# A change to a kernel

A Trainium2 kernel in raw Bass. Each change is traced through the code before it is run; then its result is given, and at the end why.

## The inputs

From the reference program:

~~~python
kernel_name = 'mk_seq_preln_d1_jaxref_r8_3629d3'
~~~

The reference program's inputs, by name, type and shape:

~~~text
L0_attn_x: float32 [8, 512, 128]
L0_attn_norm_w: float32 [128]
L0_attn_W_in: float32 [512, 128]
L0_attn_conv_w: float32 [256, 1, 4]
L0_attn_conv_b: float32 [256]
L0_attn_W_dt: float32 [256, 256]
L0_attn_b_dt: float32 [256]
L0_attn_W_B: float32 [16, 256]
L0_attn_W_C: float32 [16, 256]
L0_attn_A_log: float32 [256, 16]
L0_attn_D_param: float32 [256]
L0_attn_W_out: float32 [128, 256]
L0_attn_residual_scale: float32 []
L0_ffn_Wg: float32 [128, 16]
L0_ffn_w1: float32 [16, 128, 512]
L0_ffn_w2: float32 [16, 512, 128]
~~~

## The kernel

This version passes the check below. Parts that the changes do not touch are left out, as marked.

~~~python
from contextlib import ExitStack
import concourse.bass as bass
from concourse import mybir
ALU = mybir.AluOpType
ACT = mybir.ActivationFunctionType
AX_X = mybir.AxisListType.X
F32 = mybir.dt.float32
BF16 = mybir.dt.bfloat16
I32 = mybir.dt.int32
P = 128
SEG = 10
SLOT = SEG + 1
SPW = 6
HALF = 3
WIN = SPW * SEG
COLS = WIN + 1
TAPS = 4
GRID = WIN + TAPS
# ... lines 19 to 23 left out
def at_least(eng, sem, n):
    if isinstance(n, int) and n <= 0:
        return
    eng.wait_ge(sem, n)
def mamba_moe(nc, x, norm_w, W_in, conv_w, conv_b, W_dt, b_dt, W_B, W_C, A_log, D_param, W_out,
              residual_scale, Wg, w1, w2, out):
    B, T, DM = x.shape
    DI, NST = A_log.shape
    E, _, F = w1.shape
    H = DI // P
    RH = NST * B
    ROWS = H * RH
    NSEG = (T + SEG - 1) // SEG
    NWIN = (NSEG + SPW - 1) // SPW
    TILES = B * GRID // P
    TOK = B * T
    NT = TOK // P
    CAP = (TOK + E - 1) // E
    FC = F // P
    CT = CAP // P
    assert DM == P and TILES * P == 512 and CAP == 256 and NWIN == 9 and B * SEG * H == 160
    BS = B * SEG
    GRAN = [(0, 82), (82, 128), (128, 210), (210, ROWS)]
    NG = len(GRAN)
    SQROW = 208
    CP0 = 10
# ... lines 50 to 55 stand in the diff
        def sem(name):
            return ctx.enter_context(nc.semaphore(name))
        def dram(name, shape):
            return nc.dram_tensor(name, shape, F32, kind="Internal").ap()
        b_d = dram("b_d", (NWIN, SPW, NST, BS))
        c_d = dram("c_d", (NWIN, SPW, NP, BS))
        cdg_d = dram("cdg_d", (2, SPW, PARTS * CP0, CP0, BS))
        b0_d = dram("b0_d", (NST, B))
        xx_d = dram("xx_d", (NWIN, P, TILES * DM))
        rows_d = dram("rows_d", (TOK, 2 * DM))
        lg_d = dram("lg_d", (TOK, E))
        outr = out.rearrange("b t d -> (b t) d")
        ident = sb("ident", [P, P])
        sel = sb("sel", [P, B, B])
        ones_w = sb("ones_w", [P, P])
# ... lines 71 to 77 stand in the diff
        asc = sb("asc", [P, H, NST])
        nw = sb("nw", [P, 1])
        rs = sb("rs", [P, 1])
        wg_s = sb("wg_s", [P, E])
        eps2 = sb("eps2", [P, 2, TILES])
        eps_ln = eps2[:, 0, :]
        ones4 = sb("ones4", [P, TILES])
        minus4 = sb("minus4", [P, TILES])
        nmean2 = sb("nmean2", [P, TILES])
        nbias2 = sb("nbias2", [P, TILES])
        guard8 = sb("guard8", [B, 1])
        neghalf_e = sb("neghalf_e", [P, TILES])
        spb = sb("spb", [P, 1])
        sgb = sb("sgb", [P, 1])
# ... lines 92 to 118 left out
        thx = sb("thx", [P, H, B * COLS])
        xc = sb("xc", [P, 3, H, B * COLS])
        sgn = sb("sgn", [P, 2, H, B * COLS])
        dtb = sb("dtb", [P, 2, H, B * COLS])
        u = sb("u", [P, 2, H, B * COLS])
        bsb = sb("bsb", [P, SPW, B, SEG])
        b0b = sb("b0b", [P, NST, B])
        cs = sb("cs", [NST, PARTS, SPW * BS])
# ... lines 127 to 133 left out
        YB, PA, PB = 5, 6, 7
# ... lines 135 to 138 left out
            return t[:, hf, :].rearrange("p (b c) -> p b c", b=B)
        def rows(t, r):
            return t[:, r, :].rearrange("p (r c) -> p r c", c=SLOT)
        def bank(k):
            return ps[:, k, :]
        def bankc(k):
            return ps[:, k, 0:B * COLS]
        def upper_half(t):
            return t.bitcast(BF16).rearrange("p (c two) -> p c two", two=2)[:, :, 1]
        def region(G):
            if G % 2:
                return ps[:, 2, :]
            return ps[:, 0:2, :].rearrange("p k c -> p (k c)")
        zrow = z[:].rearrange("p (r b t) -> p r b t", r=H * NST, b=B)
# ... lines 153 to 159 stand in the diff
        ld_cd = [sem(f"ld_cd{r}") for r in range(2)]; st_cz = sem("st_cz"); st_cd = sem("st_cd")
        st_b = sem("st_b"); st_c = sem("st_c"); st_b0 = sem("st_b0"); st_xx = sem("st_xx")
        st_x1 = sem("st_x1"); st_lg = sem("st_lg")
        const_pool = sem("const_pool"); const_dve = sem("const_dve"); asc_s = sem("asc_s")
        taps_a = sem("taps_a"); taps_v = sem("taps_v"); wtr_done = sem("wtr_done"); nwh_s = sem("nwh_s")
        w_x0 = sem("w_x0"); w_x1 = sem("w_x1"); w_rest = sem("w_rest"); w_out = sem("w_out")
        ln_first = sem("ln_first"); tanh_first = sem("tanh_first")
# ... lines 167 to 173 stand in the diff
        cs_ready = sem("cs_ready"); cs_split = sem("cs_split"); bsb_ready = sem("bsb_ready"); b0_ready = sem("b0_ready")
        u_done = sem("u_done")
        tanh_done = sem("tanh_done")
        exp_done = sem("exp_done"); bm_done = sem("bm_done"); gscan = sem("gscan")
        sq_done = sem("sq_done"); nrm_done = sem("nrm_done")
        s8_ready = sem("s8_ready"); fac_done = sem("fac_done")
        nrt_done = sem("nrt_done"); rec_done = sem("rec_done")
        h0_ready = sem("h0_ready"); cb_done = sem("cb_done"); cm_done = sem("cm_done"); cp_done = sem("cp_done")
        y_done = sem("y_done"); yg_done = sem("yg_done"); pre_done = sem("pre_done")
        op_done = sem("op_done"); x1_done = sem("x1_done"); st2_done = sem("st2_done")
# ... lines 184 to 190 stand in the diff
        assert LAST_STEPS == 2
        last_done = sem("last_done"); cp_last = sem("cp_last")
        def steps(S):
            return LAST_STEPS if S == LS else SEG
        def residual(o):
            return (xx, xnb) if o == NWIN - 1 else (xxr, h2b)
        def place_of(S):
            return S // SPW, S % SPW
        dAf = scr[:]
        hf_ = h[:].rearrange("p r c -> p (r c)")
        NS = E * CT
        def take(area, start, *shape):
            n = 1
# ... lines 204 to 298 left out
        def pool_tail(pool):
# ... lines 300 to 314 left out
            pool.tensor_tensor(idw[:, :, 1, :], ohhi, place.unsqueeze(2).to_broadcast([P, NT, NS]), ALU.mult).then_inc(places_in, 1)
# ... lines 316 to 325 left out
        def act_tail(act):
# ... lines 327 to 329 left out
            act.activation(idw[:, :, 0, :], ohhi, ACT.Identity, scale=part1).then_inc(hi_ready, 1)
            act.wait_ge(ex_done, 1)
            for k in range(LOACT):
                ins = act.activation(dist[:, k, :], iol, ACT.Square, scale=-1.0, bias=lo[:, NT - LOACT + k:NT - LOACT + k + 1])
# ... lines 334 to 374 left out
        def dve_tail(dve):
# ... lines 376 to 386 left out
            dve.tensor_scalar(iot, iol[:, 0:NS], float(-NS), None, ALU.add)
            dve.tensor_scalar(iom, iol[:, 0:E], float(-E), None, ALU.add)
# ... lines 389 to 392 left out
            dve.tensor_tensor(v3(em), v3(lga), mx.unsqueeze(2).to_broadcast([P, NT, E]), ALU.subtract).then_inc(em_ready, 1)
            dve.wait_ge(em_ready, 1)
            step(dve.scalar_tensor_tensor(out=v3(cand), in0=v3(em), scalar=0.0, in1=iom.unsqueeze(1).to_broadcast([P, NT, E]),
                                          op0=ALU.is_equal, op1=ALU.mult))
            step(dve.tensor_reduce(im, v3(cand), AX_X, ALU.min))
            step(dve.tensor_tensor(e3(ohe), iom.unsqueeze(2).to_broadcast([P, E, NT]),
                                   im.unsqueeze(1).to_broadcast([P, E, NT]), ALU.is_equal))
            step(dve.tensor_tensor_scan(cum, keep, ohe, 0.0, ALU.mult, ALU.add))
            dve.tensor_copy(tot, e3(cum)[:, :, NT - 1]).then_inc(tot_ready, 1)
            dve.wait_ge(pre_mm, 1)
            dve.tensor_scalar(totp, ps[:, PRE, 0:E], -1.0, None, ALU.add).then_inc(pre_read, 1)
            dve.wait_ge(pre_read, 1)
            step(dve.tensor_tensor(e3(cand), e3(cum), totp.unsqueeze(2).to_broadcast([P, E, NT]), ALU.add))
            step(dve.tensor_tensor(cum, cand, ohe, ALU.mult))
            step(dve.tensor_reduce(loc, cum.rearrange("p (e k) -> p k e", k=NT), AX_X, ALU.add))
            step(dve.tensor_scalar(upper, loc, float(P), None, ALU.is_ge))
            dve.scalar_tensor_tensor(out=tile_no, in0=im, scalar=float(CT), in1=upper, op0=ALU.mult, op1=ALU.add)
            step(dve.scalar_tensor_tensor(out=lo, in0=upper, scalar=float(-P), in1=loc, op0=ALU.mult, op1=ALU.add))
            dve.tensor_tensor(ohhi, iot.unsqueeze(1).to_broadcast([P, NT, NS]),
                              tile_no.unsqueeze(2).to_broadcast([P, NT, NS]), ALU.is_equal).then_inc(hi_ready, 1)
# ... lines 413 to 415 left out
            step(dve.tensor_reduce(held, ps[:, SLOTS, 0:2 * NS].rearrange("p (f c) -> p c f", c=NS), AX_X, ALU.add))
            dve.tensor_scalar(gidx[:], held, float(-NT), 0.0, ALU.add, ALU.max).then_inc(idx_ready, 1)
            dve.wait_ge(ex_done, 1)
            step(dve.tensor_reduce(se, v3(ex), AX_X, ALU.add))
            step(dve.reciprocal(gw, se))
            for f in range(3):
                step(dve.tensor_copy(gparts[:, f, :], gw))
                if f < 2:
                    step(dve.tensor_tensor(gw, gw, gparts[:, f, :], ALU.subtract))
                dve.tensor_tensor(gtw[:, :, f, :], ohhi, gparts[:, f, :].unsqueeze(2).to_broadcast([P, NT, NS]),
                                  ALU.mult).then_inc(gtw_done, 1)
            step(dve.tensor_scalar(empty, held, 0.5, NO_TOKEN, ALU.is_lt, ALU.mult))
            dve.scalar_tensor_tensor(out=sidx[:], in0=held, scalar=float(-NT), in1=empty,
                                     op0=ALU.add, op1=ALU.add).then_inc(idx_ready, 1)
# ... lines 430 to 434 left out
            def take_out(e, k, before):
# ... lines 436 to 438 left out
                for t in range(CT):
                    ins = dve.scalar_tensor_tensor(out=fin[:, k, t, :], in0=ps[:, 6 + k % 2, t * P:(t + 1) * P],
                                                   scalar=gs[:, bass.ds(CT * e + t, 1)], in1=xxe[:, k, t, :],
                                                   op0=ALU.mult, op1=ALU.add)
# ... lines 443 to 445 left out
            dve.tensor_reduce(gs, ps[:, GATES, 0:3 * NS].rearrange("p (f c) -> p c f", c=NS), AX_X,
                              ALU.add).then_inc(gs_ready, 1)
# ... lines 448 to 541 left out
        def _(sp):
# ... lines 543 to 546 left out
            sp.dma_start(asc[:], A_log.rearrange("(k p) n -> p k n", p=P)).then_inc(ld_small, 16)
            sp.dma_start(rs[:], residual_scale.unsqueeze(0).to_broadcast([P, 1])).then_inc(ld_small, 16)
            sp.dma_start(bdt[:], b_dt.rearrange("(k p) -> p k", p=P), allow_slow_non_contiguous=True).then_inc(ld_small, 16)
            sp.dma_start(dpar[:], D_param.rearrange("(k p) -> p k", p=P), allow_slow_non_contiguous=True).then_inc(ld_small, 16)
            sp.dma_start(z[:, 10 * P:14 * P].rearrange("p (j c) -> p j c", j=H),
                         W_dt.rearrange("(j p) c -> p j c", p=P)).then_inc(ld_wd, 16)
# ... lines 553 to 555 left out
            sp.dma_start(z[:, 16 * P:18 * P], W_out).then_inc(ld_wo, 16)
            sp.dma_start(wg_s[:], Wg).then_inc(ld_wo, 16)
# ... lines 558 to 560 left out
            for q in range(2):
                sp.dma_start(cdg_d[q].rearrange("s k n c -> (s k n c)").rearrange("(p c) -> p c", p=12 * B),
                             cdg[0:12 * B].rearrange("p q c -> p (q c)")[:, 0:SPW * PARTS * CP0 * CP0 * BS // (12 * B)]).then_inc(st_cz, 16)
# ... lines 564 to 570 left out
            def store_c(v):
# ... lines 572 to 574 left out
                at_least(sp, cb_done, 2 * SPW * (v - 1))
# ... lines 576 to 578 left out
                for part in range(PARTS):
                    d = cdg_d[v % 2]
                    d = bass.AP(tensor=d.tensor, offset=d.offset + part * CP0 * CP0 * BS,
                                ap=[[(CP0 + 1) * BS, CP0], [PARTS * CP0 * CP0 * BS, SPW], [1, BS]])
                    sp.dma_start(d, cs[0:CP0, part].rearrange("p (s c) -> p s c", c=BS)).then_inc(st_cd, 16)
# ... lines 584 to 589 left out
            def load_cd(S):
                w, s = place_of(S)
                at_least(sp, cb_done, 2 * (S - 1))
                sp.wait_ge(st_cd, 16 * PARTS * (w + 1))
                sp.dma_start(cdg[0:PARTS * CP0, S % 2, :],
# ... lines 595 to 670 left out
        def _(pool):
            pool.memset(ident[:], 0.0).then_inc(const_pool, 1)
            pool.wait_ge(const_pool, 1)
            pool.affine_select(out=ident[:], in_=ident[:], compare_op=ALU.not_equal, fill=1.0, base=0,
                               pattern=[[-1, P]], channel_multiplier=1).then_inc(const_pool, 1)
            a1, nmean = lnp[:, 4, :], lnp[:, 5, :]
            def ln_pool(v, part):
                if part == 0:
# ... lines 679 to 681 left out
                n = [2 * part]
# ... lines 683 to 686 left out
                if part == 0:
                    step(pool.tensor_tensor(lnp[:, 6:8, :], mv[:, :, 1].unsqueeze(1).to_broadcast([P, 2, TILES]),
                                            eps2[:], ALU.add))
                    step(pool.tensor_tensor(lnp[:, 0, :], lnp[:, 6, :], neghalf_e[:], ALU.pow))
                elif part == 1:
                    step(pool.tensor_tensor(lnp[:, 1, :], lnp[:, 7, :], neghalf_e[:], ALU.pow))
                    step(pool.tensor_tensor(nmean, mv[:, :, 0], minus4[:], ALU.mult))
                else:
                    step(pool.tensor_tensor(lnp[:, 2:4, :], nmean.unsqueeze(1).to_broadcast([P, 2, TILES]),
                                            lnp[:, 0:2, :], ALU.mult))
                    step(pool.tensor_tensor(a1, lnp[:, 0, :], ones4[:], ALU.add))
            def ln_pool_first():
                pool.wait_ge(ln_stat, 1)
                pool.tensor_tensor(lnp[:, 7, :], mv[:, :, 1], eps2[:, 1, :], ALU.add).then_inc(ln_first, 1)
                pool.tensor_tensor(nmean, mv[:, :, 0], minus4[:], ALU.mult).then_inc(ln_first, 1)
# ... lines 702 to 704 left out
                pool.tensor_tensor(lnp[:, 3, :], nmean, lnp[:, 1, :], ALU.mult).then_inc(ln_first, 1)
                pool.tensor_tensor(lnp[:, 6, :], mv[:, :, 1], eps2[:, 0, :], ALU.add).then_inc(ln_first, 1)
# ... lines 707 to 709 left out
                pool.tensor_tensor(lnp[:, 2, :], nmean, lnp[:, 0, :], ALU.mult).then_inc(ln_first, 1)
                pool.tensor_tensor(a1, lnp[:, 0, :], ones4[:], ALU.add).then_inc(ln_first, 1)
            def make_u(v, hf):
                pool.wait_ge(dt_step, 2 * (v + 1))
                pool.wait_ge(xc_ready, 2 * v + hf + 1)
                at_least(pool, bm_done, 4 * SPW * (v - 1))
                pool.tensor_tensor(u[:, v % 2, hf, :], dtb[:, v % 2, hf, :], xc[:, v % 3, hf, :],
                                   ALU.mult).then_inc(u_done, 1)
            def products(S, halves=range(H)):
                w, s = place_of(S)
                pool.wait_ge(u_done, 1 if S == 0 and halves == [0] else H * (w + 1))
                pool.wait_ge(ld_bb[S % RING], 16 * (S // RING + 1))
                at_least(pool, y_done, S - RING + 1)
# ... lines 723 to 725 left out
                for hf in halves:
                    us = cols(u[:, w % 2], hf)[:, :, SEG * s + 1:SEG * s + 1 + SEG]
                    for n0 in (0, nn):
                        o = hr[:, hf * RH + n0 * B:hf * RH + (n0 + nn) * B, 1:SLOT]
                        pool.tensor_tensor(
                            o.rearrange("p (n b) t -> p n b t", b=B),
                            us.unsqueeze(1).to_broadcast([P, nn, B, SEG]),
                            bb[:, S % RING, n0 * BS:(n0 + nn) * BS].rearrange("p (n b t) -> p n b t", b=B, t=SEG),
                            ALU.mult).then_inc(bm_done, 1)
            def c_last(S):
# ... lines 736 to 741 left out
                pool.tensor_tensor(m, m, cc4[:, S % RING, :].rearrange("p (r t) -> p r t", t=SEG)[:, :, 0:n]
                                   .unsqueeze(1).to_broadcast([P, H, NP * B, n]),
                                   ALU.mult).then_inc(cp_last if S == LS else cp_done, 1)
            def split_c(v):
                pool.wait_ge(cs_ready, v + 1)
                at_least(pool, st_cd, 16 * PARTS * v)
                for part in range(1, PARTS):
                    src = cs[:, part - 1]
                    pool.tensor_tensor(cs[:, part], src, upper_half(src), ALU.subtract).then_inc(cs_split, 1)
                    pool.wait_ge(cs_split, 2 * v + part)
            def root(k):
                pool.wait_ge(s8_ready, k + 1)
                pool.tensor_tensor(nrm8[:], s8[:], guard8[:], ALU.add).then_inc(nrt_done, 1)
                pool.wait_ge(nrt_done, k + 1)
                pool.tensor_tensor(fac8[:], nrm8[:], neghalf_e[0:B, 0:1], ALU.pow).then_inc(rec_done, 1)
            def out_pool(o):
                pool.wait_ge(st2_done, o + 1)
                pool.tensor_tensor(ve2[:], mv2[:, :, 1], eps_ln, ALU.add).then_inc(rstd2_done, 1)
                pool.tensor_tensor(nmean2[:], mv2[:, :, 0], minus4[:], ALU.mult).then_inc(rstd2_done, 1)
                pool.wait_ge(rstd2_done, 4 * o + 1)
                pool.tensor_tensor(rstd2[:], ve2[:], neghalf_e[:], ALU.pow).then_inc(rstd2_done, 1)
# ... lines 763 to 768 stand in the diff
            pool.affine_select(out=tri[:], in_=tri[:], compare_op=ALU.is_gt, fill=0.0, base=0,
                               pattern=[[1, P]], channel_multiplier=-1).then_inc(const_pool, 1)
            pool.iota(iota_i[:], [[1, P]], base=0, channel_multiplier=0).then_inc(const_pool, 1)
            pool.iota(sidx[:], [[0, NT]], base=NT, channel_multiplier=NT).then_inc(const_pool, 1)
            for part in range(3):
                ln_pool(1, part)
            split_c(0)
            pool.wait_ge(pre_done, 1 + H)
            make_u(0, 0)
            root(0)
            products(0, [0])
            make_u(0, 1)
            products(0, [1])
# ... lines 782 to 800 left out
                    split_c(v1)
                if s == 4 and v1 < NWIN:
                    make_u(v1, 0)
                if S + 1 < NSEG:
                    products(S + 1, [0])
                    if s == 3 and 0 <= o < NWIN - 2:
                        out_pool(o)
                    products(S + 1, [1])
                    root(S + 1)
            c_last(NSEG - 1)
            out_pool(NWIN - 1)
            pool_tail(pool)
        @block.scalar
        def _(act):
# ... lines 815 to 821 stand in the diff
            ins.then_inc(taps_a, 1)
            act.wait_ge(ld_small, 16 * N_SMALL)
            act.activation(asc[:], asc[:], ACT.Tanh, scale=0.1).then_inc(asc_s, 1)
            act.wait_ge(asc_s, 1)
            act.activation(asc[:], asc[:], ACT.Exp, scale=10.0).then_inc(asc_s, 1)
# ... lines 827 to 835 stand in the diff
                act.copy(xnT[:].rearrange("p b t -> p (b t)"), bank(PA)).then_inc(xnT_ready, 1)
            def decay(G):
                S, g = G // NG, G % NG
                w, s = place_of(S)
                if S == 0 and g < NG - 1:
                    act.wait_ge(tanh_first, g + 1)
                elif S == 0:
                    act.wait_ge(tanh_done, 1)
                elif g == 0:
                    act.wait_ge(tanh_done, 2 * w + (1 if s < HALF else 2))
                at_least(act, gscan, G - 1)
                r0, r1 = GRAN[g]
                n = LAST_STEPS - 1 if S == LS else SEG
                act.activation(region(G)[:, 0:(r1 - r0) * SLOT].rearrange("p (r c) -> p r c", c=SLOT)[:, :, 1:1 + n],
                               zall[:, r0:r1, SEG * s:SEG * s + n], ACT.Exp, scale=16.0).then_inc(exp_done, 1)
            def square_last(S, part):
                act.wait_ge(gscan, NG * S + 3 + part)
                if part == 0:
                    act.wait_ge(nrm_done, S + 1)
                r0, r1 = ((0, SQROW), (SQROW, ROWS))[part]
                act.activation(sqb[:].rearrange("p (b r) -> p r b", b=B)[:, r0 // B:r1 // B, :],
                               rows(h, S % RING)[:, r0:r1, SEG].rearrange("p (r b) -> p r b", b=B),
                               ACT.Square).then_inc(sq_done, 1)
            def norm_x(v):
                act.wait_ge(ln_small, LNK * v)
                at_least(act, xT_done, v)
                for i in range(TILES):
                    ins = act.activation(xnb[:, i, :], xt[:, i, :], ACT.Identity, scale=lnp[:, 1, i:i + 1],
                                         bias=lnp[:, 3, i:i + 1])
                ins.then_inc(xn_ready, 1)
            def add_norm(v):
                at_least(act, st_xx, 16 * v)
                for i in range(TILES):
                    ins = act.activation(xx[:, i, :], xt[:, i, :], ACT.Identity, scale=lnp[:, 4, i:i + 1],
                                         bias=lnp[:, 2, i:i + 1])
# ... lines 871 to 882 stand in the diff
                    at_least(act, yg_done, SPW * (v - 1))
                act.activation(sgn[:, v % 2, hf, :], bankc((PA, PB)[hf]), ACT.Tanh).then_inc(tg_done, 1)
            def half_tanh_dt(v, hf):
                at_least(act, u_done, H * (v - 1))
                act.wait_ge(dt_done, 2 * v + hf + 1)
                act.activation(dtb[:, v % 2, hf, :], bankc((PA, PB)[hf]), ACT.Tanh, scale=0.5,
                               bias=bdt[:, hf:hf + 1]).then_inc(dt_read, 1)
            def evac_bc(v):
                act.wait_ge(bc_done, v + 1)
                at_least(act, st_c, 16 * v)
                at_least(act, st_cd, 16 * PARTS * v)
                at_least(act, cs_split, 2 * v)
                grp = lambda t: t.rearrange("p (b c) -> p b c", b=B)
                act.copy(cs[:, 0].rearrange("p (s b t) -> p b s t", s=SPW, b=B),
                         grp(ps[0:NST, PB, 0:B * COLS])[:, :, 0:WIN]
                         .rearrange("p b (s t) -> p b s t", t=SEG)).then_inc(cs_ready, 1)
                at_least(act, st_b, 16 * v)
                act.copy(bsb[32:32 + NST].rearrange("p s b t -> p b s t"),
                         grp(ps[32:32 + NST, PB, 0:B * COLS])[:, :, 1:COLS]
                         .rearrange("p b (s t) -> p b s t", t=SEG)).then_inc(bsb_ready, 1)
            def log_dt(v):
                act.wait_ge(dt_read, 2 * (v + 1))
                act.activation(dtb[:, v % 2], dtb[:, v % 2], ACT.Ln, scale=-0.5, bias=sgb[:, 0:1]).then_inc(ln_step, 1)
            def clamp_dt(v):
                act.wait_ge(ln_step, v + 1)
                act.activation(dtb[:, v % 2], dtb[:, v % 2], ACT.Tanh, scale=-0.5 / 0.0495,
                               bias=spb[:, 0:1]).then_inc(dt_step, 1)
            def scale_dt(v):
                act.wait_ge(dt_step, 2 * v + 1)
                act.activation(dtb[:, v % 2], dtb[:, v % 2], ACT.Copy, scale=0.0495 / 0.5, bias=0.0505).then_inc(dt_step, 1)
                act.wait_ge(dt_step, 2 * (v + 1))
            def make_h2(o):
# ... lines 915 to 921 left out
                for i in range(TILES):
                    ins = act.activation(nrm2[:, i, :], res[:, i, :], ACT.Identity, scale=rstd2[:, i:i + 1],
                                         bias=nbias2[:, i:i + 1])
                ins.then_inc(h2_ready, 1)
            def evac_h2T(o):
                act.wait_ge(h2T_done, o + 1)
                at_least(act, lg_done, o)
                act.copy(h2T[:].rearrange("p i m -> p (i m)"), bank(PB)).then_inc(h2T_ready, 1)
            def steps_tanh(v, half, k0, k1):
                if v >= NWIN:
                    return
                at_least(act, exp_done, NG * (SPW * (v - 1) + HALF * (half + 1)))
                t0 = half * HALF * SEG
                t1 = t0 + HALF * SEG
                for k in range(k0, k1):
                    hf, n = k // NST, k % NST
                    ins = act.activation(zrow[:, k, :, t0:t1],
                                         dtb[:, v % 2, hf, :].rearrange("p (b c) -> p b c", b=B)[:, :, 1 + t0:1 + t1],
                                         ACT.Tanh, scale=asc[:, hf, n:n + 1])
# ... lines 941 to 946 left out
            act.activation(wT[:, 4:8, :].rearrange("p k c -> p (k c)"), bank(1), ACT.Identity,
                           scale=nwh[:, 0:1]).then_inc(w_x1, 1)
            act.wait_ge(wtr_done, 3)
            act.activation(wT[:, 8:10, :].rearrange("p k c -> p (k c)"), ps[:, 2, 0:2 * P], ACT.Identity, scale=nwh[:, 0:1])
# ... lines 951 to 970 left out
            for S in range(NSEG):
                w, s = place_of(S)
                v1, v2, o = w + 1, w + 2, w - 1
                prep, ln, out_ = v1 < NWIN, v2 < NWIN, o >= 0
# ... lines 975 to 980 left out
                if s == 0:
                    if prep and w > 0:
                        silu_x(v1, 1)
                elif s == 1:
                    if prep:
                        half_tanh_dt(v1, 0)
                        half_tanh_dt(v1, 1)
                elif s == 2:
                    if prep:
# ... lines 990 to 993 left out
                elif s == 3:
                    if prep:
# ... lines 996 to 1040 left out
                elif s == 1:
                    steps_tanh(w, 1, 23, 27)
                    if prep:
# ... lines 1044 to 1047 left out
                elif s == 2:
                    if prep:
# ... lines 1050 to 1052 left out
                    if prep:
                        scale_dt(v1)
                    if ln:
                        add_norm(v2)
                elif s == 3:
                    steps_tanh(v1, 0, 3, 14)
                elif s == 4:
                    steps_tanh(v1, 0, 15, 24)
                    if ln:
                        silu_x(v2, 0)
                elif s == 5:
                    steps_tanh(v1, 1, 0, 9)
            make_h2(NWIN - 1)
            evac_h2T(NWIN - 1)
# ... lines 1067 to 1072 stand in the diff
            dve.memset(ones4[:], 1.0)
            dve.memset(minus4[:], -1.0).then_inc(const_dve, 1)
            for q in range(2):
                ins = dve.memset(xt[q * GRID:q * GRID + 3, :, :], 0.0)
            ins.then_inc(const_dve, 1)
            dve.memset(z[:, 14 * P:16 * P], 0.0).then_inc(const_dve, 1)
            dve.memset(sel[:], 0.0).then_inc(const_dve, 1)
            dve.memset(guard8[:], (1e-8 / MAX_NORM) ** 2)
            dve.memset(spb[:], -0.0505 * 0.5 / 0.0495)
            dve.memset(sgb[:], 0.5 + 2.0 ** -24)
            dve.memset(ones_w[:], 1.0)
            dve.memset(ones_b[:], 1.0)
            dve.wait_ge(const_dve, 4)
            dve.memset(bass.AP(tensor=sel[:].tensor, offset=sel[:].offset, ap=[sel[:].ap[0], [B + 1, B]]),
                       1.0 / MAX_NORM ** 2)
            dve.memset(cdg[:], 0.0).then_inc(const_dve, 1)
            def ln_stats(v, src, b6, m2, ready, count, step, done):
                dve.wait_ge(ready, count)
                for i in range(TILES):
                    ins = dve.bn_stats(b6[:, i, :], src[:, i, :])
# ... lines 1093 to 1098 left out
            def ln_in(v):
                src, ready, count = ((xt, ld_x0, 64), (xxr, ld_x1, 32), (xt, ld_x, 32 * (v - 1)))[min(v, 2)]
                ln_stats(v, src, bst, mv, ready, count, stat_step, ln_stat)
            def norm_x(v):
                src = (xt, xxr)[v]
# ... lines 1104 to 1108 left out
                for i in range(TILES):
                    ins = dve.tensor_scalar(xnb[:, i, :], src[:, i, :], lnp[:, 1, i:i + 1], lnp[:, 3, i:i + 1],
                                            ALU.mult, ALU.add)
                ins.then_inc(xn_ready, 1)
            def add_norm(v):
                src = (xt, xxr)[v]
# ... lines 1115 to 1117 left out
                for i in range(TILES):
                    ins = dve.tensor_scalar(xx[:, i, :], src[:, i, :], lnp[:, 4, i:i + 1], lnp[:, 2, i:i + 1],
                                            ALU.mult, ALU.add)
                ins.then_inc(xx_made, 1)
            def evac_bc():
                dve.wait_ge(bc_done, 1)
                grp = lambda t: t.rearrange("p (b c) -> p b c", b=B)
                bk = CBANK[0]
                dve.tensor_copy(b0s[32:32 + NST, :], grp(ps[32:32 + NST, bk, 0:B * COLS])[:, :, 0]).then_inc(b0_ready, 1)
                dve.tensor_copy(bsb[32:32 + NST].rearrange("p s b t -> p b s t"),
                                grp(ps[32:32 + NST, bk, 0:B * COLS])[:, :, 1:COLS]
                                .rearrange("p b (s t) -> p b s t", t=SEG)).then_inc(bsb_ready, 1)
                dve.tensor_copy(cs[:, 0].rearrange("p (s b t) -> p b s t", s=SPW, b=B),
                                grp(ps[0:NST, bk, 0:B * COLS])[:, :, 0:WIN]
                                .rearrange("p b (s t) -> p b s t", t=SEG)).then_inc(cs_ready, 1)
            def scale_dt():
# ... lines 1134 to 1142 stand in the diff
                                         in1=bankc((PA, PB)[hf]), op0=ALU.add, op1=ALU.mult).then_inc(sg_made, 1)
            def take_norm(k):
                dve.wait_ge(nrm_done, k + 1)
                dve.tensor_reduce(s8[:], ps[0:B, YB, NCOL:NCOL + H * NST], AX_X, ALU.add).then_inc(s8_ready, 1)
            def restart(k, last):
                dve.wait_ge(fac_done, k + 1)
                at_least(dve, y_done, k - RING + 1)
                dve.scalar_tensor_tensor(
                    out=rows(h, k % RING)[:, :, 0].rearrange("p (r b) -> p r b", b=B),
                    in0=ps[:, YB, FCOL:FCOL + B].unsqueeze(1).to_broadcast([P, H * NST, B]), scalar=1.0,
                    in1=last.rearrange("p (r b) -> p r b", b=B), op0=ALU.min, op1=ALU.mult).then_inc(h0_ready, 1)
            def gate_y(S):
                w, s = place_of(S)
                dve.wait_ge(y_done, S + 1)
# ... lines 1157 to 1159 left out
                dve.tensor_tensor(
                    yg[:, w % 2].rearrange("p h b t -> p (h b) t")[:, :, 3 + SEG * s:3 + SEG * (s + 1)],
                    ps[:, YB, 0:H * BS].rearrange("p (r t) -> p r t", t=SEG),
                    sgn[:, w % 2].rearrange("p h (b c) -> p (h b) c", c=COLS)[:, :, SEG * s:SEG * (s + 1)],
                    ALU.mult).then_inc(yg_done, 1)
            def scan(S, g):
# ... lines 1166 to 1172 left out
                dve.tensor_tensor_scan(hs, region(G)[:, 0:(r1 - r0) * SLOT], hs, 0.0, ALU.mult, ALU.add).then_inc(gscan, 1)
            def last_step():
# ... lines 1175 to 1177 left out
                for g in range(NG):
# ... lines 1179 to 1181 left out
                    dve.tensor_tensor(sqb[:, r0:r1], hr[:, r0:r1, 0],
                                      region(G)[:, 0:(r1 - r0) * SLOT].rearrange("p (r c) -> p r c", c=SLOT)[:, :, 1],
                                      ALU.mult).then_inc(gscan, 1)
                dve.wait_ge(gscan, NG * NSEG)
                dve.wait_ge(bm_done, 4 * NSEG)
                dve.tensor_tensor(hr[:, :, 1], hr[:, :, 1], sqb[:], ALU.add).then_inc(last_done, 1)
            def last_y():
# ... lines 1189 to 1191 left out
                yl = thx[:, 0, 0:H * B * n].rearrange("p (f b t) -> p f b t", f=H, t=n)
                xl = xc[:, w % 3].rearrange("p f (b c) -> p f b c", c=COLS)[:, :, :, SEG * s:SEG * s + n]
                sl = sgn[:, w % 2].rearrange("p f (b c) -> p f b c", c=COLS)[:, :, :, SEG * s:SEG * s + n]
# ... lines 1195 to 1197 left out
                for hf in range(H):
                    ins = dve.tensor_reduce(yl[:, hf], hr[:, hf, :, 0:n, :], AX_X, ALU.add)
                ins.then_inc(last_done, 1)
                dve.wait_ge(last_done, 2)
                for hf in range(H):
                    ins = dve.scalar_tensor_tensor(out=yl[:, hf], in0=xl[:, hf], scalar=dpar[:, hf:hf + 1], in1=yl[:, hf],
                                                   op0=ALU.mult, op1=ALU.add)
                ins.then_inc(last_done, 1)
                dve.wait_ge(last_done, 3)
                for hf in range(H):
                    ins = dve.tensor_tensor(yg[:, w % 2, hf, :, 3 + SEG * s:3 + SEG * s + n], yl[:, hf], sl[:, hf], ALU.mult)
                ins.then_inc(yg_done, 1)
            def c_mult(S, j, n0, n1):
# ... lines 1211 to 1217 left out
                dve.tensor_tensor(m, m, ps[:, bk, c0:c0 + (n1 - n0) * BS].rearrange("p (r t) -> p r t", t=SEG)[:, :, 0:n]
                                  .unsqueeze(1).to_broadcast([P, H, (n1 - n0) * B, n]),
                                  ALU.mult).then_inc(cm_done, 2 if (n0, n1) == CGRP[j] else 1)
            def add_out(o):
# ... lines 1222 to 1227 left out
                dve.scalar_tensor_tensor(out=res[:].rearrange("p i m -> p (i m)"), in0=bank(PA), scalar=rs[:, 0:1],
                                         in1=res[:].rearrange("p i m -> p (i m)"), op0=ALU.mult,
                                         op1=ALU.add).then_inc(x1_done, 1)
            def out_stats(o):
                ln_stats(o, residual(o)[0], bst2, mv2, x1_done, o + 1, stat2_step, st2_done)
            def evac_lg(o):
                dve.wait_ge(lg_done, o + 1)
                at_least(dve, st_lg, 32 * o)
                bk, c0 = (YB, LCOL) if o < NWIN - 2 else (PB, 0)
# ... lines 1237 to 1239 left out
            dve.wait_ge(ld_tap, 32)
            for k in range(TAPS):
                ins = dve.tensor_scalar(nat[:, TAPS + k, :], win_n[:, 1, :], conv_c[:, 1, k:k + 1], None, ALU.mult)
            ins.then_inc(taps_v, 1)
            dve.wait_ge(ld_small, 16 * N_SMALL)
            dve.tensor_scalar(nwh[:], nw[:], 0.5 * (1.0 + EPS_RMS) ** -0.5, None, ALU.mult).then_inc(nwh_s, 1)
# ... lines 1246 to 1248 left out
            dve.tensor_scalar(wT[:, 0:4, :].rearrange("p k c -> p (k c)"), bank(0), nwh[:, 0:1], None,
                              ALU.mult).then_inc(w_x0, 1)
# ... lines 1251 to 1253 left out
            dve.tensor_scalar(rs[:], rs[:], 0.25, 0.25, ALU.mult, ALU.add).then_inc(rs_s, 1)
            dve.wait_ge(const_pool, 2)
            for hf in range(H):
                dve.tensor_scalar(diag_d[:, hf, :], ident[:], dpar[:, hf:hf + 1], None, ALU.mult).then_inc(rs_s, 1)
# ... lines 1258 to 1266 left out
            dve.wait_ge(g_done, 2)
# ... lines 1268 to 1274 left out
            dve.tensor_tensor(u0[:], dtb[:, 0].rearrange("p h (b c) -> p (h b) c", b=B)[:, :, 0],
                              xc[:, 0].rearrange("p h (b c) -> p (h b) c", b=B)[:, :, 0], ALU.mult).then_inc(pre_done, 1)
            dve.wait_ge(pre_done, 1)
            dve.wait_ge(ld_b0, 16)
            for hf in range(H):
                dve.tensor_tensor(rows(h, 2)[:, hf * RH:(hf + 1) * RH, 1].rearrange("p (n b) -> p n b", b=B),
                                  u0[:, hf * B:(hf + 1) * B].unsqueeze(1).to_broadcast([P, NST, B]),
                                  b0b[:], ALU.mult).then_inc(pre_done, 1)
            dve.wait_ge(pre_done, 3)
            h_first = rows(h, 2)[:, :, 1]
            dve.tensor_tensor(sqb[:].rearrange("p (b r) -> p r b", b=B), h_first.rearrange("p (r b) -> p r b", b=B),
                              h_first.rearrange("p (r b) -> p r b", b=B), ALU.mult).then_inc(sq_done, 1)
# ... lines 1287 to 1290 left out
            for S in range(NSEG):
                w, s = place_of(S)
                v1, v2, o = w + 1, w + 2, w - 1
                prep, out_ = v1 < NWIN, o >= 0
# ... lines 1295 to 1309 left out
                if s == 3 and prep:
# ... lines 1311 to 1322 left out
                elif s == 0 and prep:
# ... lines 1324 to 1328 left out
                elif s == 3 and prep:
# ... lines 1330 to 1347 left out
        def _(pe):
            pe.wait_ge(const_pool, 2)
            def turn_w(k, src):
                return pe.transpose(ps[:, k // 4, (k % 4) * P:(k % 4 + 1) * P], src, ident[:])
            def turn_weights():
# ... lines 1353 to 1360 left out
                pe.wait_ge(ld_tap, 32)
                for k in range(2):
                    turn_w(8 + k, win_n[:, 2 + k, :])
                pe.wait_ge(ld_wd, 16)
# ... lines 1365 to 1371 left out
            def turn_x(v):
                pe.wait_ge(xn_ready, v + 1)
                bk = PA
                if v == 1:
                    bk = 1
                    pe.wait_ge(w_x1, 1)
                elif v > 1:
                    pe.wait_ge(sg_made, 2 * (v - 1) + 1)
                for i in range(TILES):
                    ins = pe.transpose(ps[:, bk, i * P:(i + 1) * P], xnb[:, i, :], ident[:])
                ins.then_inc(xT_done, 1)
            def project_x(v, hf, k0=0, k1=TAPS):
                if k0 == 0:
                    if hf == 0:
                        pe.wait_ge(xnT_ready, v + 1)
                        if v == 1:
                            pe.wait_ge(sg_made, 1)
# ... lines 1389 to 1397 stand in the diff
                if hf == 0:
                    at_least(pe, x1_done, v - 1)
                    pe.wait_ge(dt_read, 2 * v + 1)
                elif v == 0:
                    pe.wait_ge(dt_read, 2)
                else:
                    pe.wait_ge(cs_ready, v + 1)
                    pe.wait_ge(bsb_ready, v + 1)
# ... lines 1406 to 1413 stand in the diff
                    ins.then_inc(dt_done, 1)
            def project_bc(v, ih):
                if v == 0:
                    pe.wait_ge(xc_ready, ih + 1)
                else:
                    pe.wait_ge(dt_read, 2 * (v + 1))
                ins = pe.matmul(bankc(CBANK[0] if v == 0 else PB), wT[:, 14 + ih, :], xc[:, v % 3, ih, :], start=(ih == 0), stop=(ih == H - 1))
                if ih == H - 1:
                    ins.then_inc(bc_done, 1)
            def project_out(o):
                if o == NWIN - 1:
                    pe.wait_ge(yg_done, NSEG)
                    pe.wait_ge(x1_done, o)
                else:
                    pe.wait_ge(yg_done, SPW * (o + 1))
# ... lines 1429 to 1432 left out
                for i in range(TILES):
                    for hf in range(H):
                        ins = pe.matmul(ps[:, PA, i * P:(i + 1) * P],
# ... lines 1436 to 1438 left out
            def turn_h2(o):
# ... lines 1440 to 1445 left out
                for i in range(TILES):
                    ins = pe.transpose(ps[:, PB, i * P:(i + 1) * P], residual(o)[1][:, i, :], ident[:])
                ins.then_inc(h2T_done, 1)
            def route(o, S):
                pe.wait_ge(h2T_ready, o + 1)
                bk, c0 = PB, 0
# ... lines 1452 to 1472 left out
            def spread_c(S, j):
# ... lines 1474 to 1477 left out
                pe.matmul(ps[:, CBANK[j], 0:(n1 - n0) * BS], ones_b[:],
                          upper_half(cdg[0:PARTS * CP0, S % 2, n0 * BS:n1 * BS]),
                          start=True, stop=True).then_inc(cb_done, 1)
            def keep_clock(bk=PA):
# ... lines 1482 to 1487 left out
            def sum_y(S):
# ... lines 1489 to 1495 left out
                for hf in range(H):
                    ins = pe.matmul(ps[:, YB, hf * BS:(hf + 1) * BS], diag_d[:, hf, :],
                                    xc[:, w % 3, hf, :].rearrange("p (b c) -> p b c", c=COLS)[:, :, SEG * s:SEG * (s + 1)],
                                    start=False, stop=(hf == H - 1))
                ins.then_inc(y_done, 1)
            turn_weights()
            turn_x(0)
            pe.wait_ge(ld_wo, 32)
# ... lines 1504 to 1511 left out
            project_dt(0, 0, 0)
            project_bc(0, 0)
            project_dt(0, 1, 0)
            project_dt(0, 0, 1)
            project_dt(0, 1, 1)
# ... lines 1517 to 1529 left out
            for S in range(NSEG):
                w, s = place_of(S)
                v1, v2, o = w + 1, w + 2, w - 1
                prep, ln, out_ = v1 < NWIN, v2 < NWIN, o >= 0
# ... lines 1534 to 1547 left out
                if s == 1 or w == NWIN - 1:
                    spread_c(S, 1)
                if S == 0:
                    for _ in range(4):
                        keep_clock(CBANK[1])
                if s == 2 and out_:
                    project_out(o)
                if s == 3 and ln:
                    turn_x(v2)
                if s == 4 and out_:
                    turn_h2(o)
                if S == 2:
                    for _ in range(2):
                        keep_clock(CBANK[1])
# ... lines 1562 to 1569 stand in the diff
                    project_x(v2, 0, 0, 1)
                if s == 4 and ln:
                    project_x(v2, 0, 3, 4)
                if s == 5 and ln:
                    project_x(v2, 1, 2, 3)
                if S + 2 == NSEG:
                    for _ in range(2):
                        keep_clock(PB)
                norm_spread(S + 1)
                if S == 0:
# ... lines 1580 to 1585 stand in the diff
                    project_bc(v1, 1)
                if s == 2 and prep:
                    project_gate(v1, 0)
                    project_gate(v1, 1)
                if s == 3 and ln:
                    project_x(v2, 0, 1, 3)
                if s == 4 and ln:
                    project_x(v2, 1, 0, 2)
                if s == 5 and ln:
                    project_x(v2, 1, 3, 4)
                    project_dt(v2, 0, 0)
            turn_h2(NWIN - 1)
            route(NWIN - 1, NSEG)
            pe_tail(pe)
# ... lines 1600 to 1620 left out
~~~

## The check

Each version is built for the chip and then run in the instruction-level simulator with its race detector on. The run must end, and the outputs must be finite and agree with the reference within bounds. A version can fail by a data race, a semaphore race, a deadlock, NaN or inf, wrong values, a read of memory that it has not written, or a refusal by the build. The simulator fills memory that was never written with NaN and refuses most reads of bytes that still belong to an earlier tile. The race detector takes semaphore waits and drains, with what follows from them, as order. Queue order serves between TensorE's matmuls and transposes, except in the row-tile case below; on another engine it does not order a compute instruction's write after an earlier compute instruction's read, whatever the distance. It also counts as data races, when nothing orders them, two engines on one PSUM bank and 32-partition quadrant, reads included; two matmuls from different row tiles of one tiling mode into one bank and quadrant; and two Pool instructions in which different Q7 cores both read or both write the same 16 partitions, the cores being counted from each operand's start partition. A wait on an engine's compute instruction covers its earlier compute instructions. Most reads of SBUF or PSUM bytes last written under another tensor's name are refused, padding included.

## Change 1, to the kernel above

~~~diff
--- before.py
+++ after.py
@@ -50,6 +50,7 @@
     CGRP = [(0, 6), (6, CP0)]
     NP = NST - CP0
     PARTS = 3
+    BROW = 2 * 32 + 1
     with ExitStack() as ctx:
         def sb(name, shape, dt=F32):
             return ctx.enter_context(nc.sbuf_tensor(name, shape, dt))
@@ -71,7 +72,8 @@
         ones_b = sb("ones_b", [PARTS * CP0, P], BF16)
         wT = sb("wT", [P, 18, P])
         conv_c = sb("conv_c", [P, H, TAPS])
-        cbh = sb("cbh", [P, H])
+        cbr = sb("cbr", [BROW, DI])
+        half_b = sb("half_b", [BROW, B * COLS], BF16)
         bdt = sb("bdt", [P, H])
         dpar = sb("dpar", [P, H])
         diag_d = sb("diag_d", [P, H, P])
@@ -153,7 +155,7 @@
         zall = z[:].rearrange("p (r t) -> p r t", t=WIN)
         nat = z[:, 0:18 * P].rearrange("p (k c) -> p k c", c=P)
         win_n = z[:, 18 * P:22 * P].rearrange("p (k c) -> p k c", c=P)
-        ld_tap = sem("ld_tap"); ld_small = sem("ld_small"); ld_wd = sem("ld_wd"); ld_wo = sem("ld_wo")
+        ld_tap = sem("ld_tap"); ld_small = sem("ld_small"); ld_cb = sem("ld_cb"); ld_wd = sem("ld_wd"); ld_wo = sem("ld_wo")
         ld_bc = sem("ld_bc"); ld_x0 = sem("ld_x0"); ld_x1 = sem("ld_x1"); ld_x = sem("ld_x"); ld_xx = sem("ld_xx")
         ld_bb = [sem(f"ld_bb{r}") for r in range(RING)]; ld_b0 = sem("ld_b0")
         ld_cc = [sem(f"ld_cc{r}") for r in range(RING)]
@@ -167,7 +169,7 @@
         rs_s = sem("rs_s"); da_zero = sem("da_zero")
         ln_stat = sem("ln_stat"); ln_small = sem("ln_small"); xx_made = sem("xx_made"); xn_ready = sem("xn_ready")
         xT_done = sem("xT_done"); xnT_ready = sem("xnT_ready")
-        xh_done = sem("xh_done"); g_done = sem("g_done"); x_read = sem("x_read"); tg_done = sem("tg_done")
+        xh_done = sem("xh_done"); th_done = sem("th_done"); cb_split = sem("cb_split"); g_done = sem("g_done"); tg_done = sem("tg_done")
         xc_ready = sem("xc_ready"); sg_made = sem("sg_made")
         dt_done = sem("dt_done"); bc_done = sem("bc_done"); dt_read = sem("dt_read");
         ln_step = sem("ln_step"); dt_step = sem("dt_step")
@@ -184,7 +186,7 @@
         rstd2_done = sem("rstd2_done"); h2_ready = sem("h2_ready"); h2T_done = sem("h2T_done")
         h2T_ready = sem("h2T_ready"); lg_done = sem("lg_done"); lg_ready = sem("lg_ready")
         stat_step = sem("stat_step"); stat2_step = sem("stat2_step")
-        N_SMALL = 6
+        N_SMALL = 5
         LAST_SEGS = NSEG - SPW * (NWIN - 1)
         LS = NSEG - 1
         LAST_STEPS = T - SEG * LS
@@ -763,6 +765,12 @@
                 pool.wait_ge(rstd2_done, 4 * o + 3)
                 pool.tensor_tensor(nbias2[:], nmean2[:], rstd2[:], ALU.mult).then_inc(rstd2_done, 1)
             pool.wait_ge(const_dve, 1)
+            pool.wait_ge(const_pool, 2)
+            pool.wait_ge(ld_cb, 16 * PARTS)
+            for n, row in enumerate((1, 2, 2)):
+                v = cbr[32 * row:32 * row + 1, :]
+                pool.tensor_tensor(v, v, upper_half(v), ALU.subtract).then_inc(cb_split, 1)
+                pool.wait_ge(cb_split, n + 2)
             ln_pool_first()
             pool.memset(tri[:], 1.0).then_inc(const_pool, 1)
             pool.wait_ge(const_pool, 3)
@@ -815,7 +823,9 @@
             act.dma_start(win_n, W_in.rearrange("(k p) c -> p k c", p=P)).then_inc(ld_tap, 16)
             act.dma_start(conv_c[:], conv_w.rearrange("(k p) o t -> p k (o t)", p=P)).then_inc(ld_tap, 16)
             act.dma_start(nw[:], norm_w.rearrange("(p o) -> p o", o=1)).then_inc(ld_small, 16)
-            act.dma_start(cbh[:], conv_b.rearrange("(k p) -> p k", p=P), allow_slow_non_contiguous=True).then_inc(ld_small, 16)
+            act.wait_ge(cb_split, 1)
+            for part in range(PARTS):
+                act.dma_start(cbr[32 * part:32 * part + 1, :], conv_b.unsqueeze(0)).then_inc(ld_cb, 16)
             act.wait_ge(ld_tap, 32)
             for k in range(TAPS):
                 ins = act.activation(nat[:, k, :], win_n[:, 0, :], ACT.Identity, scale=conv_c[:, 0, k:k + 1])
@@ -827,9 +837,8 @@
             act.wait_ge(asc_s, 2)
             act.mul(asc[:], asc[:], -1.0 / 16.0).then_inc(asc_s, 1)
             act.activation(rs[:], rs[:], ACT.Tanh, scale=0.5).then_inc(rs_s, 1)
-            act.mul(cbh[:], cbh[:], 0.5).then_inc(asc_s, 1)
             act.mul(bdt[:], bdt[:], 0.5).then_inc(asc_s, 1)
-            act.wait_ge(asc_s, 5)
+            act.wait_ge(asc_s, 4)
             def evac_xT(v):
                 act.wait_ge(xT_done, v + 1)
                 at_least(act, g_done, 2 * v)
@@ -871,12 +880,8 @@
                 ins.then_inc(xx_made, 1)
             def silu_x(v, hf):
                 at_least(act, xc_ready, 2 * (v - 1) + hf + 1)
-                at_least(act, y_done, SPW * (v - 2))
-                at_least(act, u_done, H * (v - 2))
                 act.wait_ge(xh_done, 2 * v + hf + 1)
-                src = bankc((PA, PB)[hf])
-                act.activation(thx[:, hf, :], src, ACT.Tanh, bias=cbh[:, hf:hf + 1])
-                act.activation(xc[:, v % 3, hf, :], src, ACT.Identity, bias=cbh[:, hf:hf + 1]).then_inc(x_read, 1)
+                act.activation(thx[:, hf, :], bankc((PA, PB)[hf]), ACT.Tanh).then_inc(th_done, 1)
             def tanh_gate(v, hf):
                 act.wait_ge(g_done, 2 * v + hf + 1)
                 if hf == 0:
@@ -1067,6 +1072,8 @@
             act_tail(act)
         @block.vector
         def _(dve):
+            dve.memset(cbr[:], 0.0).then_inc(cb_split, 1)
+            dve.memset(half_b[:], 0.5)
             dve.memset(neghalf_e[:], -0.5)
             dve.memset(eps2[:, 0, :], EPS_LN)
             dve.memset(eps2[:, 1, :], EPS_RMS * EPS_LN / (1.0 + EPS_RMS))
@@ -1134,9 +1141,11 @@
                 dve.wait_ge(dt_step, 1)
                 dve.tensor_scalar(dtb[:, 0], dtb[:, 0], 0.0495 / 0.5, 0.0505, ALU.mult, ALU.add).then_inc(dt_step, 1)
             def make_xc(v, hf):
-                dve.wait_ge(x_read, 2 * v + hf + 1)
+                dve.wait_ge(th_done, 2 * v + hf + 1)
+                at_least(dve, y_done, SPW * (v - 2))
+                at_least(dve, u_done, H * (v - 2))
                 dve.scalar_tensor_tensor(out=xc[:, v % 3, hf, :], in0=thx[:, hf, :], scalar=1.0,
-                                         in1=xc[:, v % 3, hf, :], op0=ALU.add, op1=ALU.mult).then_inc(xc_ready, 1)
+                                         in1=bankc((PA, PB)[hf]), op0=ALU.add, op1=ALU.mult).then_inc(xc_ready, 1)
             def make_gate(v, hf):
                 dve.wait_ge(tg_done, 2 * v + hf + 1)
                 dve.scalar_tensor_tensor(out=sgn[:, v % 2, hf, :], in0=sgn[:, v % 2, hf, :], scalar=1.0,
@@ -1389,9 +1398,14 @@
                     else:
                         at_least(pe, sg_made, 2 * v)
                         at_least(pe, h2T_ready, v - 2)
+                if k0 == 0:
+                    if v == 0:
+                        pe.wait_ge(cb_split, 4)
+                    pe.matmul(bankc((PA, PB)[hf]), upper_half(cbr[:, hf * P:(hf + 1) * P]), half_b[:],
+                              start=True, stop=False)
                 for k in range(k0, k1):
                     ins = pe.matmul(bankc((PA, PB)[hf]), wT[:, hf * TAPS + k, :], xnT[:, :, k:k + COLS],
-                                    start=(k == 0), stop=(k == TAPS - 1))
+                                    start=False, stop=(k == TAPS - 1))
                 if k1 == TAPS:
                     ins.then_inc(xh_done, 1)
             def project_gate(v, hf):
@@ -1406,8 +1420,7 @@
                 pe.matmul(bankc((PA, PB)[hf]), wT[:, 8 + hf, :], xnT[:, :, 3:GRID],
                           start=True, stop=True).then_inc(g_done, 1)
             def project_dt(v, hf, ih):
-                pe.wait_ge(xc_ready, 2 * v + ih + 1)
-                pe.wait_ge(x_read, 2 * v + hf + 1)
+                pe.wait_ge(xc_ready, 2 * v + max(ih, hf) + 1)
                 ins = pe.matmul(bankc((PA, PB)[hf]), wT[:, 10 + hf * H + ih, :], xc[:, v % 3, ih, :],
                                 start=(ih == 0), stop=(ih == H - 1))
                 if ih == H - 1:
@@ -1562,8 +1575,6 @@
                 norm_sum(S + 1)
                 if s != 1 and w < NWIN - 1:
                     spread_c(S, 1)
-                if s == 0 and prep and w > 0:
-                    project_dt(v1, 1, 0)
                 if s == 1 and prep:
                     project_bc(v1, 0)
                 if s == 3 and ln:
@@ -1580,6 +1591,8 @@
                     project_dt(v1, 0, 0)
                     project_dt(v1, 1, 0)
                 if s == 0 and prep:
+                    if w > 0:
+                        project_dt(v1, 1, 0)
                     project_dt(v1, 0, 1)
                     project_dt(v1, 1, 1)
                 if s == 1 and prep:
~~~

### Trace

1. The diff, hunk by hunk:
 - `BROW = 65`.
 - `cbh` is replaced by `cbr` [65, DI=256] F32 and `half_b` [65, B*COLS] BF16.
 - Semaphore `ld_cb` is added; `x_read` gives way to `th_done` and `cb_split`.
 - `N_SMALL` goes from 6 to 5.
 - Pool gets a `const_pool` wait, an `ld_cb` wait and three in-place subtractions on rows 32, 64, 64 of `cbr`.
 - ACT issues three loads of `conv_b` into rows 0, 32, 64.
 - ACT drops `mul(cbh)`, and its `asc_s` wait goes from 5 to 4.
 - `silu_x` keeps only the Tanh and loses the `y_done` and `u_done` waits.
 - DVE zeroes `cbr` and sets `half_b` to 0.5.
 - `make_xc` reads bank PA or PB itself and takes over the moved waits.
 - `project_x` opens each group with a bias matmul.
 - `project_dt` waits on `xc_ready` only, and its (v1,1,0) call moves behind `norm_spread`.

2. Sizes. From `B * SEG * H == 160`, with DI=256 giving H=2, B is 8. COLS is 61, so `B*COLS` is 488, which is 1952 B of a 2 KiB bank. `half_b` takes 976 B and `cbr` 1024 B per partition, while `cbh` gave back 8 B. The growth is about 2 KB; many allocations are left out, so no total can be formed.

3. Counts. The printed `ld_small` increments are `asc`, `rs`, `bdt`, `dpar` on SP and `nw` on ACT, which is five, matching `N_SMALL = 5` now that the `cbh` load is gone. `asc_s` gets Tanh 1, Exp 2, the mul by -1/16 3 and the `bdt` mul 4, and the wait is 4.

4. Chain of `cb_split`. DVE's first instruction zeroes `cbr` and gives 1. ACT passes `wait_ge(cb_split, 1)` and starts three loads; each gives 16, so `ld_cb` ends at 48 = 16*PARTS. The Trainium skill says that only the full count shows all data landed, and Pool waits for all 48. Pool then gives 2, 3, 4 and waits n+2 = 2, 3, 4 after each. Can another increment meet ACT's wait for 1? Pool's come only after the loads, which come after that wait, so the order is total. Pool's new `const_pool` wait for 2 is met by its own `memset` and `affine_select`, issued earlier, and `const_dve` 1 needs only DVE memsets. No cycle arises here.

5. Values of the split. Row 0 holds b. Row 32 holds b − hi(b). Row 64 gets that subtraction, then the same again on the remainder. The matmul takes `upper_half` of each row, so the sum is hi + mid + low, covering the 24-bit significand, and times 0.5 it is half the bias. The other 62 rows are zero from the memset, so no NaN enters the contraction. The old path used `cbh*0.5`, hence the same quantity.

6. In-place Pool operands: out and in0 are `v` and in1 is the upper half of the same words, element by element, so no element is written ahead of another's read. Both operands start on one partition. The two row-64 instructions use the same core counted from the start partition, and `wait_ge(cb_split, 3)` lies between them. The F32 minus BF16 mix is what `split_c` issues, and neither operand is in PSUM.

7. Does PE see `half_b`? Its memset carries no increment, and `cb_split` 1 belongs to the instruction before it. PE runs `turn_x(0)` first, with `pe.wait_ge(xn_ready, v + 1)`. That increment comes from DVE `norm_x(0)`, much later on DVE, and a wait covers earlier instructions. `cbr` rows come through `cb_split` 4, behind Pool, behind `ld_cb`. Both reads are ordered.

8. Is the bias matmul legal? Both operands are BF16 with K=65 from partition 0, M=128, N=488, into fp32 PSUM. The stationary step is 2 elements, and its start is 2 bytes past a word, which is BF16-aligned. K=65 exceeds 64 rows and so is not one of the smaller row tiles; it shares the full row span with the K=128 taps.

9. Accumulation. `start=True` now sits only on the bias matmul, and taps 0..3 have `start=False`. The printed pieces for a middle window are (v2,0): 0–1, 1–3, 3–4 and (v2,1): 0–2, 2–3, 3–4; each half has exactly one piece with k0=0. The bias sets the bits over all 488 columns in four quadrants, so the taps add. The bias matmul stands after the waits of the `if k0 == 0` block, thus behind the bank's release (`sg_made`, `h2T_ready`, `xnT_ready`). The startup calls are left out, but a whole group passes through k0=0 by default.

10. Banks PA/PB among three engines. PE gives `xh_done`; ACT waits 2v+hf+1, reads, gives `th_done`; DVE waits 2v+hf+1, reads, gives `xc_ready`; PE's next write to the bank is `project_dt`. With v=0: (0,0,0) writes PA after `xc_ready` 1; (0,1,0) writes PB after 2, by max(0,1); (0,0,1) and (0,1,1) wait 2. For v=4 the same calls wait 9 and 10. Each start in PB is therefore behind DVE's read of PB. Using `xc_ready` 2v+1 for (v,1,0) would have been short, but `max(ih, hf)` excludes it.

11. Could another PE writer enter between? `project_out`, `turn_x` and `project_gate` for a window come after the `project_dt` calls in the loop. `spread_c` goes to CBANK, and `keep_clock(PB)` appears only at S+2 == NSEG, with no x projection pending. The body of `keep_clock` is left out. Had it waited on the deleted `x_read`, the diff would show it.

12. Removed ACT waits. They guarded the write into `xc[v%3]` against window v-3; that write now lives on DVE, and `make_xc` carries `y_done >= 6(v-2)` and `u_done >= 2(v-2)`. For v=3 that is 6 and 2, precisely window 0 finished. For v=8 it is 36 and 12. `thx` is still guarded by `xc_ready` 2(v-1)+hf+1 on ACT. Other printed ACT writers, such as `half_tanh_dt`, `tanh_gate` and `evac_bc`, keep their own waits.

13. Deadlock? `make_xc(v,0)` runs in window v-2, after steps up to 6(v-2)-1, so `y_done` is owed by earlier work. For w>0, `project_dt(v1,1,0)` now needs 2v1+2, but it stands directly before `project_dt(v1,0,1)`, which already needed 2v1+2. At S=0, (1,1,0) likewise precedes (1,0,1). In the loop PE gains no wait ahead of `norm_spread`, so DVE's `restart` chain is not held there.

14. DVE operands in `make_xc`: `thx` is in SBUF and `bankc` is the only PSUM tensor input, which meets the skill's limit of one. The result is (tanh+1)*half, as before.

15. No fault stands. The riskiest access is DVE's new read of PA/PB against PE's next start, closed by `pe.wait_ge(xc_ready, 2 * v + max(ih, hf) + 1)`. What remains open are the SBUF total and unprinted lines. The forecast is a pass.

Verdict before the run: it passes the check (chance of passing: 87 in 100).

### Result

The version passed the check.

## Why change 1 passed

A near version failed with a data race:

~~~text
RaceCondition: Serialization hazard (Pool instruction with Q7 core 2 reading SBUF partitions 32-47 then Pool instruction with Q7 core 0 reading SBUF partitions 32-47): the earlier instruction is Pool instruction #7 and engine Pool is only synchronized with Pool instructions through #5 when the current instruction issues; two Q7 cores both reading, or both writing, the same 16 SBUF partitions at the same time can corrupt data and hang the Pool engine (seen on trn2 hardware). Make the Pool engine wait for the earlier instruction's completion before it issues the current one.
Earlier instruction:
[cut]
~~~

From that version to this one:

~~~diff
--- before.py
+++ after.py
@@ -766,4 +766,5 @@
                 pool.tensor_tensor(nbias2[:], nmean2[:], rstd2[:], ALU.mult).then_inc(rstd2_done, 1)
             pool.wait_ge(const_dve, 1)
+            pool.wait_ge(const_pool, 2)
             pool.wait_ge(ld_cb, 16 * PARTS)
             for n, row in enumerate((1, 2, 2)):
~~~

The added Pool subtractions could most easily have broken against Pool's own earlier work. `affine_select` runs over `ident[:]` from partition 0, so its core 2 reads partitions 32-47. The first subtraction, on `cbr[32 * row:32 * row + 1, :]` with row 1, starts at partition 32. Its cores count from there, so core 0 takes that 16-partition group.

The line that keeps this right is `pool.wait_ge(const_pool, 2)`. The memset and the `affine_select` give one increment each, so 2 means both are complete before the subtraction issues.

The near version lacks only that line. Its message names core 2 then core 0, both reading partitions 32-47, with Pool synchronized through #5 while the earlier instruction is #7. The text naming #7 is cut, but the `affine_select` is the only Pool instruction before the subtractions that reads SBUF, so it is #7. `pool.wait_ge(ld_cb, 16 * PARTS)` orders Pool after the loads and `const_dve` orders it after DVE; neither waits for Pool itself.

The rule, two cores on the same 16 partitions, comes from the check and the message; the message says it was seen on trn2 hardware. The GPSIMD page adds that consecutive Pool instructions are no barrier between cores. After each subtraction, `pool.wait_ge(cb_split, n + 2)` covers the next one and `ln_pool_first()`. This version on a chip: not run.

The trace in hindsight. The forecast was right, but the deciding hazard was not traced. Step 4 treats the `const_pool` wait only as something that must be met. Step 6 counts cores from the start partition, yet applies that only to the two row-64 instructions, not to `affine_select` followed by row 32. Step 15 therefore puts the greatest risk at PA and PB.

The recounts hold: five `ld_small` increments, `asc_s` 4, `cb_split` 4, 62 zero rows, waits 9 and 10 for v=4. One sentence is false: step 11 puts `turn_x` for a window after its `project_dt` calls, but `turn_x(v2)` at `s == 3` precedes `project_dt(v2, 0, 0)` at `s == 5`. It also precedes that window's `project_x` calls, so the conclusion that it does not come between stands.

Step 7 took the source of `xn_ready` from a call that is left out; step 9 on the startup pieces and step 11 on `keep_clock` also leaned on left-out lines. The pass settles the open SBUF total and shows no fault from those lines in the simulator.

To carry over. When a change adds a Pool instruction on an operand starting at a partition other than 0, count its Q7 cores from that start and check that Pool waits for completion of its own earlier instructions touching the same 16 partitions.
